# A change to a kernel

A Trainium2 kernel in raw Bass. Each change is traced through the code before it is run; then its result is given, and at the end why.

## The inputs

From the reference program:

~~~python
kernel_name = 'mk_recurrent_d1_jaxref_r8_bffde0'
_drawn_inputs = setup_inputs
def setup_inputs(seed: int=0):
    np.random.seed(seed)
    _w = jnp.asarray
    def _L0_attn_setup():
        import jax, jax.numpy as jnp
        import numpy as np
        from jax.scipy.special import logsumexp
        B, L, E = (2, 128, 128)
        H, D = (8, 64)
        N_ITERS = 20
        key = jax.random.key(seed)
        ks = jax.random.split(key, 5)
        s_in = 1.0 / np.sqrt(E)
        s_out = 1.0 / np.sqrt(H * D)
        return {'x': jax.random.normal(ks[0], (B, L, E), jnp.float32), 'Wq': jax.random.normal(ks[1], (E, H * D), jnp.float32) * s_in, 'bq': jnp.zeros((H * D,), jnp.float32), 'Wk': jax.random.normal(ks[2], (E, H * D), jnp.float32) * s_in, 'bk': jnp.zeros((H * D,), jnp.float32), 'Wv': jax.random.normal(ks[3], (E, H * D), jnp.float32) * s_in, 'bv': jnp.zeros((H * D,), jnp.float32), 'Wo': jax.random.normal(ks[4], (H * D, E), jnp.float32) * s_out, 'bo': jnp.zeros((E,), jnp.float32)}
    _L0_attn_in = _L0_attn_setup()
    def _L0_ffn_setup():
        import jax, jax.numpy as jnp
        import numpy as np
        B, N, D = (4, 256, 128)
        SPARSITY = 0.01
        key = jax.random.key(seed)
        k1, k2, k3 = jax.random.split(key, 3)
        x = jax.random.normal(k1, (B, N, D), dtype=jnp.float32)
        spatial = jax.random.normal(k2, (D, D), dtype=jnp.float32) * 0.02
        freq = jnp.fft.fft(spatial, axis=-1)
        k = int(D * SPARSITY)
        mag = jnp.abs(freq)
        kth = jax.lax.top_k(mag, k)[0][:, -1:]
        w_sparse = jnp.where(mag >= kth, freq, 0.0 + 0j)
        bias = jax.random.normal(k3, (D,), dtype=jnp.float32) * 0.01
        return {'x': x, 'w_freq_real': jnp.real(w_sparse).astype(jnp.float32), 'w_freq_imag': jnp.imag(w_sparse).astype(jnp.float32), 'bias': bias}
    _L0_ffn_in = _L0_ffn_setup()
    _d = {'L0_attn_x': _L0_attn_in['x'], 'L0_attn_Wq': _L0_attn_in['Wq'], 'L0_attn_bq': _L0_attn_in['bq'], 'L0_attn_Wk': _L0_attn_in['Wk'], 'L0_attn_bk': _L0_attn_in['bk'], 'L0_attn_Wv': _L0_attn_in['Wv'], 'L0_attn_bv': _L0_attn_in['bv'], 'L0_attn_Wo': _L0_attn_in['Wo'], 'L0_attn_bo': _L0_attn_in['bo'], 'L0_ffn_w_freq_real': _L0_ffn_in['w_freq_real'], 'L0_ffn_w_freq_imag': _L0_ffn_in['w_freq_imag'], 'L0_ffn_bias': _L0_ffn_in['bias']}
    _x0 = _d['L0_attn_x']
    _d['L0_attn_x'] = jax.random.normal(jax.random.fold_in(jax.random.key(seed), 1), (2, 1024, 128), dtype=_x0.dtype)
    del _x0
    return _d
def setup_inputs(seed=0):
    import zlib
    import numpy as np
    out = dict(_drawn_inputs(seed))
    spreads = {'L0_attn_bq': (0.0, 0.8),
     'L0_attn_bk': (0.0, 0.8),
     'L0_attn_bv': (0.0, 0.342),
     'L0_attn_bo': (0.0, 0.351)}
    factors = {'L0_ffn_bias': 8.0}
    for name, (base, spread) in spreads.items():
        noise = np.random.default_rng([zlib.crc32(name.encode()), seed]).standard_normal(out[name].shape)
        drawn = base * np.exp(spread * noise) if base else spread * noise
        out[name] = jnp.asarray(drawn.astype(out[name].dtype))
    for name, factor in factors.items():
        out[name] = (out[name] * factor).astype(out[name].dtype)
    return out
~~~

## The kernel

This version passes the check below.

~~~python
from contextlib import ExitStack
import math
import concourse.bass as bass
from concourse import mybir
F32 = mybir.dt.float32
F16 = mybir.dt.float16
BF16 = mybir.dt.bfloat16
ACT = mybir.ActivationFunctionType
ALU = mybir.AluOpType
AX = mybir.AxisListType
P = 128
B, L, E = 2, 1024, 128
H, D = 8, 64
NT = L // P
NM = B * H
ITERS = 20
HALF = ITERS // 2
EPS = 1e-5
SCALE = 1.0 / math.sqrt(D)
SHIFT = 14 * math.log(2.0)
G = 4
GW = P // G
HALF_L = L // 2
A_ROW = D
def high_halves(ap):
    return ap.bitcast(BF16)[:, 1::2]
def prologue(nc, x, wq, bq, wk, bk, wv, bv, w_re, w_im, f_bias, dft_cos, dft_sin, q_hi, q_lo, k_hi, k_lo, v_dram, g_dram):
    T = B * NT
    with ExitStack() as ctx:
        def sb(name, shape, dt=F32):
            return ctx.enter_context(nc.sbuf_tensor(name, shape, dt))
        def sem(name):
            return ctx.enter_context(nc.semaphore(name))
        x_sb = sb("p_x", [P, T, E])
        sq = sb("p_sq", [P, T, E])
        xT = sb("p_xT", [P, B * L])
        wq_sb, wk_sb, wv_sb = sb("p_wq", [P, H * D]), sb("p_wk", [P, H * D]), sb("p_wv", [P, H * D])
        bq_sb, bk_sb = sb("p_bq", [P, H // 2]), sb("p_bk", [P, H // 2])
        bv_sb, fb_sb = sb("p_bv", [P, H * D]), sb("p_fb", [P, E])
        wr, wi = sb("p_wr", [P, P]), sb("p_wi", [P, P])
        dc, ds_ = sb("p_dc", [P, P]), sb("p_ds", [P, P])
        neg_ds = sb("p_nds", [P, P])
        ar, ai = sb("p_ar", [P, P]), sb("p_ai", [P, P])
        meff = sb("p_meff", [P, P])
        ident = sb("p_id", [P, P])
        mean, var, rstd = sb("p_mean", [P, T]), sb("p_var", [P, T]), sb("p_rstd", [P, T])
        eps = sb("p_eps", [P, 1])
        hi = {n: sb(f"p_{n}h", [P, H // 2, B * L], F16) for n in "qk"}
        lo = {n: sb(f"p_{n}l", [P, H // 2, B * L], F16) for n in "qk"}
        v_sb = sb("p_v", [P, T, H * D])
        y = sb("p_y", [P, T, E])
        sig = sb("p_sig", [P, T, E])
        ps = [ctx.enter_context(nc.psum_tensor(f"p_ps{i}", [P, 512], F32)) for i in range(8)]
        x_in, w_in, c_in = sem("x_in"), sem("w_in"), sem("c_in")
        const_ready, ln_step, var_ready, std_ready = sem("const_ready"), sem("ln_step"), sem("var_ready"), sem("std_ready")
        tr_done, tr_copied = sem("tr_done"), sem("tr_copied")
        mm_done, hi_done, lo_done = sem("mm_done"), sem("hi_done"), sem("lo_done")
        f_done, f_copied = sem("f_done"), sem("f_copied")
        v_mm, v_done, y_mm, y_done, sig_done, g_done = (sem(n) for n in ("v_mm", "v_done", "y_mm", "y_done", "sig_done", "g_done"))
        written = sem("written")
        block = ctx.enter_context(nc.Block())
        QK = [(n, pair, c) for pair in range(H // 2) for n in "qk" for c in range(B * L // 512)]
        N_QK = len(QK)
        @block.sync
        def _(sp):
            sp.dma_start(x_sb[:, :, :], x.rearrange("b (t p) e -> p (b t) e", p=P)).then_inc(x_in, 16)
            for dst, src in ((dc, dft_cos), (ds_, dft_sin), (wr, w_re), (wi, w_im)):
                sp.dma_start(dst[:, :], src).then_inc(c_in, 16)
            for dst, src in ((wq_sb, wq), (wk_sb, wk), (wv_sb, wv)):
                sp.dma_start(dst[:, :], src).then_inc(w_in, 16)
            for dst, src in ((bq_sb, bq), (bk_sb, bk)):
                sp.dma_start(dst[:, :], src.rearrange("(c p) -> p c", p=P), allow_slow_non_contiguous=True).then_inc(w_in, 16)
            sp.dma_start(bv_sb[:, :], bv.rearrange("(a n) -> a n", a=1).partition_broadcast(P)).then_inc(w_in, 16)
            sp.dma_start(fb_sb[:, :], f_bias.rearrange("(a n) -> a n", a=1).partition_broadcast(P)).then_inc(w_in, 16)
            n_out = 0
            for i, (n, pair, c) in enumerate(QK):
                if c % 2 == 0:
                    continue
                b = c // 2
                sp.wait_ge(hi_done, i + 1)
                sp.wait_ge(lo_done, i + 1)
                m = b * H + 2 * pair
                for src, dst in ((hi[n], q_hi if n == "q" else k_hi), (lo[n], q_lo if n == "q" else k_lo)):
                    sp.dma_start(dst[m:m + 2].rearrange("m d t -> (m d) t"), src[:, pair, b * L:(b + 1) * L]).then_inc(written, 16)
                    n_out += 1
            for t in range(T):
                sp.wait_ge(v_done, t + 1)
                b, tb = t // NT, t % NT
                sp.dma_start(v_dram[b * H:(b + 1) * H, :, tb, :].rearrange("h p d -> p h d"),
                             v_sb[:, t, :].rearrange("p (h d) -> p h d", h=H)).then_inc(written, 16)
                n_out += 1
            sp.wait_ge(g_done, 1)
            sp.dma_start(g_dram, y[:, :, :]).then_inc(written, 16)
            sp.wait_ge(written, 16 * (n_out + 1))
        @block.gpsimd
        def _(pool):
            nc.gpsimd.memset(eps[:, :], EPS).then_inc(const_ready, 1)
            nc.gpsimd.memset(ident[:, :], 0.0).then_inc(const_ready, 1)
            pool.wait_ge(const_ready, 2)
            nc.gpsimd.affine_select(out=ident[:, :], in_=ident[:, :], compare_op=ALU.not_equal, fill=1.0,
                                    base=0, pattern=[[-1, P]], channel_multiplier=1).then_inc(const_ready, 1)
            pool.wait_ge(c_in, 64)
            nc.gpsimd.tensor_scalar(neg_ds[:, :], ds_[:, :], -1.0, None, ALU.mult).then_inc(const_ready, 1)
        @block.vector
        def _(dve):
            n = [0]
            def step(ins):
                n[0] += 1
                ins.then_inc(ln_step, 1)
                dve.wait_ge(ln_step, n[0])
            def over(ap):
                return ap.unsqueeze(2).broadcast_to([P, T, E])
            dve.wait_ge(x_in, 16)
            step(nc.vector.reduce_sum(mean[:, :], x_sb[:, :, :], axis=AX.X))
            step(nc.vector.tensor_scalar(mean[:, :], mean[:, :], 1.0 / E, None, ALU.mult))
            step(nc.vector.tensor_tensor(x_sb[:, :, :], x_sb[:, :, :], over(mean[:, :]), ALU.subtract))
            step(nc.vector.tensor_tensor(sq[:, :, :], x_sb[:, :, :], x_sb[:, :, :], ALU.mult))
            nc.vector.reduce_sum(var[:, :], sq[:, :, :], axis=AX.X).then_inc(var_ready, 1)
            dve.wait_ge(std_ready, 1)
            step(nc.vector.reciprocal(rstd[:, :], var[:, :]))
            step(nc.vector.tensor_tensor(x_sb[:, :, :], x_sb[:, :, :], over(rstd[:, :]), ALU.mult))
            for c in range(T // 4):
                dve.wait_ge(tr_done, c + 1)
                nc.vector.tensor_copy(xT[:, c * 512:(c + 1) * 512], ps[c][:, :]).then_inc(tr_copied, 1)
            dve.wait_ge(w_in, 16 * 7)
            for i, (nm, pair, c) in enumerate(QK):
                dve.wait_ge(hi_done, i + 1)
                bias = (bq_sb if nm == "q" else bk_sb)[:, pair:pair + 1]
                nc.vector.scalar_tensor_tensor(lo[nm][:, pair, c * 512:(c + 1) * 512], ps[i % 4][:, :], bias,
                                               hi[nm][:, pair, c * 512:(c + 1) * 512], ALU.add, ALU.subtract).then_inc(lo_done, 1)
            for i, dst in enumerate((ar, ai, meff)):
                dve.wait_ge(f_done, i + 1)
                nc.vector.tensor_scalar(dst[:, :], ps[4 + i][:, 0:P], 1.0 if i < 2 else 1.0 / E, None, ALU.mult).then_inc(f_copied, 1)
            for t in range(T):
                dve.wait_ge(v_mm, t + 1)
                nc.vector.tensor_tensor(v_sb[:, t, :], ps[t % 4][:, :], bv_sb[:, :], ALU.add).then_inc(v_done, 1)
            for c in range(T // 4):
                dve.wait_ge(y_mm, c + 1)
                nc.vector.tensor_tensor(y[:, 4 * c:4 * c + 4, :], ps[4 + c % 2][:, :].rearrange("p (t e) -> p t e", t=4),
                                        fb_sb[:, :].unsqueeze(1).broadcast_to([P, 4, E]), ALU.add).then_inc(y_done, 1)
            dve.wait_ge(sig_done, 1)
            nc.vector.tensor_tensor(y[:, :, :], y[:, :, :], sig[:, :, :], ALU.mult).then_inc(g_done, 1)
        @block.scalar
        def _(act):
            act.wait_ge(var_ready, 1)
            act.wait_ge(const_ready, 1)
            nc.scalar.activation(var[:, :], var[:, :], ACT.Sqrt, bias=eps[:, 0:1], scale=1.0 / E).then_inc(std_ready, 1)
            act.wait_ge(w_in, 16 * 7)
            for i, (n, pair, c) in enumerate(QK):
                act.wait_ge(mm_done, i + 1)
                bias = (bq_sb if n == "q" else bk_sb)[:, pair:pair + 1]
                nc.scalar.activation(hi[n][:, pair, c * 512:(c + 1) * 512], ps[i % 4][:, :], ACT.Identity, bias=bias).then_inc(hi_done, 1)
            act.wait_ge(y_done, T // 4)
            nc.scalar.activation(sig[:, :, :], y[:, :, :], ACT.Sigmoid).then_inc(sig_done, 1)
        @block.tensor
        def _(pe):
            pe.wait_ge(const_ready, 3)
            pe.wait_ge(std_ready, 1)
            pe.wait_ge(ln_step, 6)
            for c in range(T // 4):
                for j in range(4):
                    last = nc.tensor.transpose(ps[c][:, j * P:(j + 1) * P], x_sb[:, 4 * c + j, :], ident[:, :])
                last.then_inc(tr_done, 1)
            pe.wait_ge(tr_copied, T // 4)
            pe.wait_ge(w_in, 16 * 7)
            for i, (n, pair, c) in enumerate(QK):
                if i >= 4:
                    pe.wait_ge(lo_done, i - 3)
                w = (wq_sb if n == "q" else wk_sb)[:, pair * P:(pair + 1) * P]
                nc.tensor.matmul(ps[i % 4][:, :], w, xT[:, c * 512:(c + 1) * 512], start=True, stop=True).then_inc(mm_done, 1)
            pe.wait_ge(c_in, 64)
            pe.wait_ge(const_ready, 4)
            nc.tensor.matmul(ps[4][:, 0:P], wr[:, :], dc[:, :], start=True, stop=False)
            nc.tensor.matmul(ps[4][:, 0:P], wi[:, :], ds_[:, :], start=False, stop=True).then_inc(f_done, 1)
            nc.tensor.matmul(ps[5][:, 0:P], wi[:, :], dc[:, :], start=True, stop=False)
            nc.tensor.matmul(ps[5][:, 0:P], wr[:, :], neg_ds[:, :], start=False, stop=True).then_inc(f_done, 1)
            pe.wait_ge(f_copied, 2)
            nc.tensor.matmul(ps[6][:, 0:P], ar[:, :], dc[:, :], start=True, stop=False)
            nc.tensor.matmul(ps[6][:, 0:P], ai[:, :], neg_ds[:, :], start=False, stop=True).then_inc(f_done, 1)
            for t in range(T):
                pe.wait_ge(lo_done, N_QK)
                if t >= 4:
                    pe.wait_ge(v_done, t - 3)
                nc.tensor.matmul(ps[t % 4][:, :], xT[:, t * P:(t + 1) * P], wv_sb[:, :], start=True, stop=True).then_inc(v_mm, 1)
            pe.wait_ge(f_copied, 3)
            for c in range(T // 4):
                if c >= 2:
                    pe.wait_ge(y_done, c - 1)
                for j in range(4):
                    t = 4 * c + j
                    last = nc.tensor.matmul(ps[4 + c % 2][:, j * P:(j + 1) * P], xT[:, t * P:(t + 1) * P], meff[:, :],
                                            start=True, stop=True)
                last.then_inc(y_mm, 1)
def sinkhorn(nc, q_hi, q_lo, k_hi, k_lo, v_dram, o_dram):
    with ExitStack() as ctx:
        def sb(name, shape, dt=F32):
            return ctx.enter_context(nc.sbuf_tensor(name, shape, dt))
        def sem(name):
            return ctx.enter_context(nc.semaphore(name))
        k_jp = [sb(f"k_jp{s}", [P, NT, 2, L], F16) for s in range(3)]
        k_ip = [sb(f"k_ip{s}", [P, 2, NT, L], F16) for s in range(3)]
        q_main, q_ext = sb("q_main", [P, L], F16), sb("q_ext", [P, L], F16)
        k_main, k_ext = sb("k_main", [P, L], F16), sb("k_ext", [P, L], F16)
        vals = sb("vals", [P, NT * D])
        vals_bf = sb("vals_bf", [P, 3, NT * D], BF16)
        blocks = sb("blocks", [P, NT * GW])
        vec = {(s, side): sb(f"vec_{side}{s}", [P, NT * 3]) for s in range(3) for side in "uv"}
        ident = sb("ident", [P, P], F16)
        maxima = sb("maxima", [P, NT])
        neg_max = sb("neg_max", [P, NT], F16)
        ps_mv = {r: ctx.enter_context(nc.psum_tensor(f"ps_{r}", [P, 512], F32)) for r in "XY"}
        ps_log = [ctx.enter_context(nc.psum_tensor(f"ps_log{i}", [P, 2, 512], F32)) for i in range(2)]
        ps_row = ctx.enter_context(nc.psum_tensor("ps_row", [P, 2, 512], F32))
        init, ident_zero = sem("init"), sem("ident_zero")
        qk_in, v_in, o_out = sem("qk_in"), sem("v_in"), sem("o_out")
        mv_done = {r: sem(f"mv_done_{r}") for r in "XY"}
        chain = {r: sem(f"chain_{r}") for r in "XY"}
        vec_ready = {r: sem(f"vec_ready_{r}") for r in "XY"}
        log_ready, rows_done = sem("log_ready"), sem("rows_done")
        max_step, neg_ready, bias_ready = sem("max_step"), sem("neg_ready"), sem("bias_ready")
        row_ps, row_ready = sem("row_ps"), sem("row_ready")
        turned = sem("turned")
        exp_done, lo_done = sem("exp_done"), sem("lo_done")
        v0_exp, v0_step, v0_ready = sem("v0_exp"), sem("v0_step"), sem("v0_ready")
        w_step, w_copied, w_ready = sem("w_step"), sem("w_copied"), sem("w_ready")
        av_mm, av_sum = sem("av_mm"), sem("av_sum")
        o_ready = sem("o_ready")
        block = ctx.enter_context(nc.Block())
        def o_stage(s):
            return k_ip[s][:, 0, 0, :].bitcast(F32)
        def vec3(s, side):
            return vec[s, side][:, :].rearrange("p (t c) -> p t c", c=3)
        def vec_bf(s, side):
            return vec[s, side][:, :].bitcast(BF16).rearrange("p (t c two) -> p t c two", c=3, two=2)[:, :, :, 1]
        def slot(m_mod):
            return m_mod % 3
        def count(role, R, it, half):
            first = 2 * HALF * (R - 1) if role == "X" else 2 * HALF * R
            return first + 2 * it + half
        def role_slot(role, s):
            return slot(s + 2) if role == "X" else slot(s)
        def wait(eng, semaphore, value):
            if not isinstance(value, int) or value > 0:
                eng.wait_ge(semaphore, value)
        def rounds(eng, one_round):
            one_round(-1, 2, False, False, True, False)
            one_round(0, 0, False, True, True, False)
            one_round(1, 1, True, True, True, False)
            with eng.Fori(0, 4) as t:
                for c in range(3):
                    one_round(t * 3 + (2 + c), (2 + c) % 3, True, True, True, True)
            one_round(14, 14 % 3, True, True, True, True)
            one_round(15, 0, True, True, False, True)
            one_round(16, 1, True, False, False, True)
            one_round(17, 2, False, False, False, True)
        @block.tensor
        def _(pe):
            def product(role, R, s, it, half):
                n = count(role, R, it, half)
                ms = role_slot(role, s)
                wait(pe, vec_ready[role], n)
                if isinstance(it, int) and it == 0 and half == 0:
                    if role == "X":
                        pe.wait_ge(vec_ready["Y"], 2 * HALF * R)
                    else:
                        pe.wait_ge(v0_ready, R + 1)
                        pe.wait_ge(lo_done, 1 + NT * (R + 1))
                if isinstance(it, int) and it == 0 and half == 1 and role == "Y":
                    pe.wait_ge(turned, 16 * NT * (R + 1))
                w = vec_bf(ms, "v" if half == 0 else "u")
                for t in range(NT):
                    for h in range(2):
                        k = k_jp[ms][:, t, h, :] if half == 0 else k_ip[ms][:, h, t, :]
                        for g in range(G):
                            moving = k.rearrange("p (b g q) -> p g b q", g=G, q=GW)[:, g]
                            last = nc.tensor.matmul(ps_mv[role][GW * g:GW * g + 3, 0:NT * GW], w[:, t, :], moving,
                                                    start=(t == 0 and h == 0), stop=(t == NT - 1 and h == 1))
                last.then_inc(mv_done[role], 1)
            def row_logits(m, t, buf):
                pe.wait_ge(qk_in, 96 * (m + 1))
                pe.wait_ge(lo_done, 1 + NT * m)
                pe.wait_ge(rows_done, 2 + NT * m + t - 1)
                for f in range(2):
                    last = nc.tensor.matmul(ps_log[buf][:, f, :], q_main[0:D, bass.ts(t, P)],
                                            k_main[0:D, f * HALF_L:(f + 1) * HALF_L], start=True, stop=True)
                last.then_inc(log_ready, 1)
            def column_logits(m, t, buf):
                pe.wait_ge(row_ready, m + 1)
                pe.wait_ge(lo_done, 1 + NT * m + (t - buf))
                for f in range(2):
                    cols = slice(f * HALF_L, (f + 1) * HALF_L)
                    nc.tensor.matmul(ps_log[buf][:, f, :], k_main[:, bass.ts(t, P)], q_main[:, cols], start=True, stop=False)
                    last = nc.tensor.matmul(ps_log[buf][:, f, :], k_ext[0:A_ROW + 1, bass.ts(t, P)], q_ext[0:A_ROW + 1, cols],
                                            start=False, stop=True)
                last.then_inc(log_ready, 1)
            def shifts_as_row(m):
                pe.wait_ge(neg_ready, (NT + 1) * m + 1)
                for t in range(NT):
                    last = nc.tensor.matmul(ps_row[A_ROW:A_ROW + 1, t // 4, (t % 4) * P:(t % 4 + 1) * P], neg_max[:, t:t + 1],
                                            ident[:, :], start=True, stop=True)
                last.then_inc(row_ps, 1)
            def values(R, s, c):
                if c == 0:
                    pe.wait_ge(w_ready, R - 1)
                if c >= 2:
                    pe.wait_ge(av_sum, 4 * (R - 2) + c - 1)
                k = k_jp[slot(s + 1)]
                for i in range(2):
                    for t in range(NT):
                        for h in range(2):
                            last = nc.tensor.matmul(ps_row[:, c % 2, i * 3 * D:(i + 1) * 3 * D],
                                                    k[:, t, h, (2 * c + i) * P:(2 * c + i + 1) * P],
                                                    vals_bf[:, :, t * D:(t + 1) * D],
                                                    start=(t == 0 and h == 0), stop=(t == NT - 1 and h == 1))
                last.then_inc(av_mm, 1)
            pe.wait_ge(init, INIT)
            def one_round(R, s, has_x, has_y, builds, finishes):
                m = R + 1
                def step(it, after=lambda slot_no: None):
                    for half in range(2):
                        if has_x:
                            product("X", R, s, it, half)
                        after(2 * half)
                        if has_y:
                            product("Y", R, s, it, half)
                        after(2 * half + 1)
                step(0, lambda n: values(R, s, n) if finishes else None)
                if builds:
                    with pe.Fori(0, NT // 4) as i:
                        step(i + ROWS_IT, lambda n: row_logits(m, i * 4 + n, n % 2))
                    step(SHIFT_IT, lambda n: shifts_as_row(m) if n == 1 else None)
                if builds:
                    with pe.Fori(0, NT // 2) as i:
                        step(i + COLUMNS_IT, lambda n: column_logits(m, i * 2 + n // 2, n // 2) if n % 2 == 0 else None)
                if has_x or has_y:
                    with pe.Fori(COLUMNS_IT + NT // 2 if builds else 1, HALF) as it:
                        step(it)
            rounds(pe, one_round)
        @block.vector
        def _(dve):
            for r in "XY":
                nc.vector.memset(ps_mv[r][:, :], 0.0).then_inc(rows_done, 1)
            nc.vector.memset(k_ext[A_ROW:A_ROW + 1, :], 1.0).then_inc(lo_done, 1)
            def split(s, side, semaphore, n):
                v, bf = vec3(s, side), vec_bf(s, side)
                nc.vector.tensor_tensor(v[:, :, 1], v[:, :, 0], bf[:, :, 0], ALU.subtract).then_inc(semaphore, 1)
                dve.wait_ge(semaphore, n + 1)
                return nc.vector.tensor_tensor(v[:, :, 2], v[:, :, 1], bf[:, :, 1], ALU.subtract)
            def factor(role, R, s, it, half):
                n = count(role, R, it, half)
                side = "u" if half == 0 else "v"
                ms = role_slot(role, s)
                v = vec3(ms, side)
                tiles = blocks[:, :].rearrange("p (b r) -> p b r", r=GW)
                dve.wait_ge(mv_done[role], n + 1)
                nc.vector.transpose(tiles, ps_mv[role][:, 0:NT * GW].rearrange("p (b q) -> p b q", b=NT)).then_inc(chain[role], 1)
                dve.wait_ge(chain[role], 4 * n + 1)
                nc.vector.reduce_sum(v[:, :, 2], tiles[:, :, 0:3], axis=AX.X).then_inc(chain[role], 1)
                dve.wait_ge(chain[role], 4 * n + 2)
                nc.vector.reciprocal(v[:, :, 0], v[:, :, 2]).then_inc(chain[role], 1)
                dve.wait_ge(chain[role], 4 * n + 3)
                split(ms, side, chain[role], 4 * n + 3).then_inc(vec_ready[role], 1)
            def row_max(m, t, buf):
                dve.wait_ge(log_ready, 2 * NT * m + t + 1)
                nc.vector.reduce_max(maxima[:, bass.ts(t, 1)], ps_log[buf][:, :, :], axis=AX.XY).then_inc(rows_done, 1)
            def negate_rows(m):
                dve.wait_ge(rows_done, 2 + NT * m + NT)
                nc.vector.tensor_scalar(neg_max[:, :], maxima[:, :], -1.0, None, ALU.mult).then_inc(neg_ready, 1)
            def column_max(m, t, buf):
                col = bass.ts(t, 1)
                dve.wait_ge(log_ready, 2 * NT * m + NT + t + 1)
                nc.vector.reduce_max(maxima[:, col], ps_log[buf][:, :, :], axis=AX.XY).then_inc(max_step, 1)
                dve.wait_ge(max_step, NT * m + t + 1)
                nc.vector.tensor_scalar(neg_max[:, col], maxima[:, col], -1.0, None, ALU.mult).then_inc(neg_ready, 1)
                dve.wait_ge(neg_ready, (NT + 1) * m + t + 2)
                nc.vector.tensor_scalar(maxima[:, col], neg_max[:, col], SCALE, SHIFT, ALU.mult, ALU.add).then_inc(bias_ready, 1)
            def low_part(m, s, t, buf):
                k = k_jp[slot(s + 1)]
                dve.wait_ge(exp_done, 2 * NT * m + 2 * t + 2)
                nc.vector.tensor_tensor(k[:, bass.ds(t, 1), 1, :], ps_log[buf][:, :, :].rearrange("p f n -> p (f n)").unsqueeze(1),
                                        k[:, bass.ds(t, 1), 0, :], ALU.subtract).then_inc(lo_done, 1)
            def sum_values(R, s, c):
                o = o_stage(slot(s + 1)).rearrange("p (t d) -> p t d", d=D)
                dve.wait_ge(av_mm, 4 * (R - 2) + c + 1)
                nc.vector.reduce_sum(o[:, 2 * c:2 * c + 2, :],
                                     ps_row[:, c % 2, 0:6 * D].rearrange("p (i c d) -> p i d c", i=2, c=3),
                                     axis=AX.X).then_inc(av_sum, 1)
            def one_round(R, s, has_x, has_y, builds, finishes):
                m = R + 1
                def step(it, after=lambda slot_no: None):
                    for half in range(2):
                        if has_x:
                            factor("X", R, s, it, half)
                        after(2 * half)
                        if has_y:
                            factor("Y", R, s, it, half)
                        after(2 * half + 1)
                step(0, lambda n: sum_values(R, s, n) if finishes else None)
                if builds:
                    with dve.Fori(0, NT // 4) as i:
                        step(i + ROWS_IT, lambda n: row_max(m, i * 4 + n, n % 2))
                    negate_rows(m)
                    step(SHIFT_IT)
                if builds:
                    with dve.Fori(0, NT // 2) as i:
                        step(i + COLUMNS_IT, lambda n: (low_part(m, s, i * 2 + n // 2, n // 2) if n % 2 else
                                                   column_max(m, i * 2 + n // 2, n // 2)))
                    dve.wait_ge(v0_exp, m + 1)
                    split(slot(s + 1), "v", v0_step, m).then_inc(v0_ready, 1)
                if has_x or has_y:
                    with dve.Fori(COLUMNS_IT + NT // 2 if builds else 1, HALF) as it:
                        step(it)
            rounds(dve, one_round)
        @block.scalar
        def _(act):
            def exponentials(m, s, t, buf):
                k = k_jp[slot(s + 1)]
                logits = ps_log[buf][:, :, :].rearrange("p f n -> p (f n)")
                bias = maxima[:, bass.ds(t, 1)]
                act.wait_ge(bias_ready, NT * m + t + 1)
                nc.scalar.activation(k[:, bass.ds(t, 1), 0, :], logits.unsqueeze(1), ACT.Exp, bias=bias, scale=SCALE).then_inc(exp_done, 1)
                nc.scalar.activation(logits, logits, ACT.Exp, bias=bias, scale=SCALE).then_inc(exp_done, 1)
            act.wait_ge(init, INIT)
            def one_round(R, s, has_x, has_y, builds, finishes):
                m = R + 1
                if finishes:
                    for c in range(2):
                        act.wait_ge(w_step, 2 * (R - 2) + c + 1)
                        nc.scalar.activation(vals_bf[:, c, :], vals[:, :], ACT.Copy).then_inc(w_copied, 1)
                if not builds:
                    return
                act.wait_ge(row_ps, m + 1)
                nc.scalar.activation(q_ext[A_ROW:A_ROW + 1, :], ps_row[A_ROW:A_ROW + 1, :, :].rearrange("p f n -> p (f n)"), ACT.Copy)\
                    .then_inc(row_ready, 1)
                wait(act, av_mm, 4 * (m - 2) if not isinstance(m, int) or m >= 3 else 0)
                wait(act, turned, 16 * NT * (m - 2) if not isinstance(m, int) or m >= 3 else 0)
                with act.Fori(0, NT // 2) as i:
                    for j in range(2):
                        exponentials(m, s, i * 2 + j, j)
                nc.scalar.activation(vec3(slot(s + 1), "v")[:, :, 0], neg_max[:, :], ACT.Exp, scale=-SCALE).then_inc(v0_exp, 1)
            rounds(act, one_round)
        @block.gpsimd
        def _(pool):
            nc.gpsimd.memset(ident[:, :], 0.0).then_inc(ident_zero, 1)
            pool.wait_ge(ident_zero, 1)
            nc.gpsimd.affine_select(out=ident[:, :], in_=ident[:, :], compare_op=ALU.not_equal, fill=1.0,
                                    base=0, pattern=[[-1, P]], channel_multiplier=1).then_inc(init, 1)
            def one_round(R, s, has_x, has_y, builds, finishes):
                if not finishes:
                    return
                ms = slot(s + 1)
                pool.wait_ge(vec_ready["X"], 2 * HALF * (R - 1))
                pool.wait_ge(v_in, 16 * (R - 1))
                v = vec3(ms, "v")[:, :, 0].unsqueeze(2).broadcast_to([P, NT, D])
                first = vals[:, :].rearrange("p (t d) -> p t d", d=D)
                nc.gpsimd.tensor_tensor(first, first, v, ALU.mult).then_inc(w_step, 1)
                pool.wait_ge(w_copied, 2 * (R - 2) + 1)
                nc.gpsimd.tensor_tensor(vals[:, :], vals[:, :], vals_bf[:, 0, :], ALU.subtract).then_inc(w_step, 1)
                pool.wait_ge(w_copied, 2 * (R - 2) + 2)
                nc.gpsimd.tensor_tensor(vals_bf[:, 2, :], vals[:, :], vals_bf[:, 1, :], ALU.subtract).then_inc(w_ready, 1)
                o = o_stage(ms).rearrange("p (t d) -> p t d", d=D)
                u = vec3(ms, "u")[:, :, 0].unsqueeze(2).broadcast_to([P, NT, D])
                pool.wait_ge(av_sum, 4 * (R - 1))
                nc.gpsimd.tensor_tensor(o, o, u, ALU.mult).then_inc(o_ready, 1)
            rounds(pool, one_round)
        @block.sync
        def _(sp):
            sp.wait_ge(init, INIT)
            def one_round(R, s, has_x, has_y, builds, finishes):
                m = R + 1
                if builds:
                    wait(sp, log_ready, 2 * NT * m)
                    for dst, src in ((q_main[0:D, :], q_hi), (q_main[D:P, :], q_lo), (q_ext[0:D, :], q_hi),
                                     (k_main[0:D, :], k_hi), (k_main[D:P, :], k_hi), (k_ext[0:D, :], k_lo)):
                        sp.dma_start(dst.unsqueeze(1), src[bass.ds(m, 1)].rearrange("m d t -> d m t")).then_inc(qk_in, 16)
                if finishes:
                    sp.wait_ge(av_mm, 4 * (R - 1))
                if has_x:
                    sp.dma_start(vals[:, :].unsqueeze(1),
                                 v_dram[bass.ds(R - 1, 1)].rearrange("m p t d -> p m (t d)")).then_inc(v_in, 16)
                if finishes:
                    sp.wait_ge(o_ready, R - 1)
                    o = o_stage(slot(s + 1))
                    sp.dma_start(o_dram[bass.ds(R - 2, 1)].rearrange("m p t d -> p m (t d)"), o.unsqueeze(1)).then_inc(o_out, 16)
                if builds:
                    if finishes:
                        sp.wait_ge(o_out, 16 * (R - 1))
                    for t in range(NT):
                        sp.wait_ge(lo_done, 1 + NT * m + t + 1)
                        sp.dma_start_transpose(k_ip[slot(s + 1)][:, :, :, t * P:(t + 1) * P].rearrange("p h t n -> p (h t) n"),
                                               k_jp[slot(s + 1)][:, t, :, :].rearrange("p h n -> p (h n)")).then_inc(turned, 16)
            for R in range(-1, NM + 2):
                one_round(R, R % 3, 1 <= R <= NM, 0 <= R < NM, R + 1 < NM, R >= 2)
            sp.wait_ge(o_out, 16 * NM)
ROWS_IT, SHIFT_IT, COLUMNS_IT = 1, 3, 4
INIT = 1
def epilogue(nc, x, wo, bo, o_dram, g_dram, out):
    T = B * NT
    with ExitStack() as ctx:
        def sb(name, shape, dt=F32):
            return ctx.enter_context(nc.sbuf_tensor(name, shape, dt))
        def sem(name):
            return ctx.enter_context(nc.semaphore(name))
        o_sb = sb("e_o", [P, B, NT, H * D])
        oT = sb("e_oT", [P, 2, 512])
        wo_sb = sb("e_wo", [P, H // 2, E])
        bo_sb = sb("e_bo", [P, E])
        x_sb, g_sb, y = sb("e_x", [P, T, E]), sb("e_g", [P, T, E]), sb("e_y", [P, T, E])
        ident = sb("e_id", [P, P])
        ps_t = [ctx.enter_context(nc.psum_tensor(f"e_pt{i}", [P, 512], F32)) for i in range(2)]
        ps_y = [ctx.enter_context(nc.psum_tensor(f"e_py{i}", [P, 512], F32)) for i in range(2)]
        o_in, w_in, xg_in, written = [sem("o_in0"), sem("o_in1")], sem("w_in"), sem("xg_in"), sem("written")
        id_step, tr_done, tr_copied, y_mm, y_done, y_step = (sem(n) for n in ("id_step", "tr_done", "tr_copied", "y_mm", "y_done", "y_step"))
        block = ctx.enter_context(nc.Block())
        out_v = out.rearrange("b (t p) e -> p (b t) e", p=P)
        @block.sync
        def _(sp):
            for b in range(B):
                for h in range(H):
                    sp.dma_start(o_sb[:, b, :, h * D:(h + 1) * D], o_dram[b * H + h]).then_inc(o_in[b], 16)
            sp.dma_start(wo_sb[:, :, :], wo.rearrange("(c p) e -> p c e", p=P)).then_inc(w_in, 16)
            sp.dma_start(bo_sb[:, :], bo.rearrange("(a n) -> a n", a=1).partition_broadcast(P)).then_inc(w_in, 16)
            sp.dma_start(x_sb[:, :, :], x.rearrange("b (t p) e -> p (b t) e", p=P)).then_inc(xg_in, 16)
            sp.dma_start(g_sb[:, :, :], g_dram).then_inc(xg_in, 16)
            for c in range(T // 4):
                sp.wait_ge(y_done, c + 1)
                sp.dma_start(out_v[:, 4 * c:4 * c + 4, :], y[:, 4 * c:4 * c + 4, :]).then_inc(written, 16)
            sp.wait_ge(written, 16 * (T // 4))
        @block.gpsimd
        def _(pool):
            nc.gpsimd.memset(ident[:, :], 0.0).then_inc(id_step, 1)
            pool.wait_ge(id_step, 1)
            nc.gpsimd.affine_select(out=ident[:, :], in_=ident[:, :], compare_op=ALU.not_equal, fill=1.0,
                                    base=0, pattern=[[-1, P]], channel_multiplier=1).then_inc(id_step, 1)
        @block.tensor
        def _(pe):
            pe.wait_ge(id_step, 2)
            pe.wait_ge(w_in, 32)
            def project(t):
                pe.wait_ge(tr_copied, t + 1)
                if t >= 8 and t % 4 == 0:
                    pe.wait_ge(y_done, t // 4 - 1)
                for pair in range(H // 2):
                    last = nc.tensor.matmul(ps_y[t // 4 % 2][:, (t % 4) * P:(t % 4 + 1) * P], oT[:, t % 2, pair * P:(pair + 1) * P],
                                            wo_sb[:, pair, :], start=(pair == 0), stop=(pair == H // 2 - 1))
                last.then_inc(y_mm, 1)
            for t in range(T):
                b, tb = t // NT, t % NT
                pe.wait_ge(o_in[b], 16 * H)
                if t >= 2:
                    pe.wait_ge(tr_copied, t - 1)
                for pair in range(H // 2):
                    last = nc.tensor.transpose(ps_t[t % 2][:, pair * P:(pair + 1) * P],
                                               o_sb[:, b, tb, pair * P:(pair + 1) * P], ident[:, :])
                last.then_inc(tr_done, 1)
                if t:
                    project(t - 1)
            project(T - 1)
        @block.scalar
        def _(act):
            for t in range(T):
                act.wait_ge(tr_done, t + 1)
                if t >= 2:
                    act.wait_ge(y_mm, t - 1)
                nc.scalar.activation(oT[:, t % 2, :], ps_t[t % 2][:, :], ACT.Copy).then_inc(tr_copied, 1)
        @block.vector
        def _(dve):
            n = 0
            dve.wait_ge(xg_in, 32)
            dve.wait_ge(w_in, 32)
            for c in range(T // 4):
                part = slice(4 * c, 4 * c + 4)
                dve.wait_ge(y_mm, 4 * c + 4)
                nc.vector.tensor_tensor(y[:, part, :], ps_y[c % 2][:, :].rearrange("p (t e) -> p t e", t=4),
                                        bo_sb[:, :].unsqueeze(1).broadcast_to([P, 4, E]), ALU.add).then_inc(y_step, 1)
                dve.wait_ge(y_step, 2 * c + 1)
                nc.vector.tensor_tensor(y[:, part, :], y[:, part, :], g_sb[:, part, :], ALU.mult).then_inc(y_step, 1)
                dve.wait_ge(y_step, 2 * c + 2)
                nc.vector.tensor_tensor(y[:, part, :], y[:, part, :], x_sb[:, part, :], ALU.add).then_inc(y_done, 1)
def build(nc, a, out):
    def scratch(name, shape, dt):
        return nc.dram_tensor(name, shape, dt, kind="Internal").ap()
    q_hi, q_lo, k_hi, k_lo = (scratch(n, [NM, D, L], F16) for n in ("q_hi", "q_lo", "k_hi", "k_lo"))
    v_dram = scratch("v_scratch", [NM, P, NT, D], F32)
    o_dram = scratch("o_scratch", [NM, P, NT, D], F32)
    g_dram = scratch("g_scratch", [P, B * NT, E], F32)
    prologue(nc, a["L0_attn_x"], a["L0_attn_Wq"], a["L0_attn_bq"], a["L0_attn_Wk"], a["L0_attn_bk"], a["L0_attn_Wv"], a["L0_attn_bv"],
             a["L0_ffn_w_freq_real"], a["L0_ffn_w_freq_imag"], a["L0_ffn_bias"], a["dft_cos"], a["dft_sin"],
             q_hi, q_lo, k_hi, k_lo, v_dram, g_dram)
    sinkhorn(nc, q_hi, q_lo, k_hi, k_lo, v_dram, o_dram)
    epilogue(nc, a["L0_attn_x"], a["L0_attn_Wo"], a["L0_attn_bo"], o_dram, g_dram, out)
_INS = ["L0_attn_x", "L0_attn_Wq", "L0_attn_bq", "L0_attn_Wk", "L0_attn_bk", "L0_attn_Wv", "L0_attn_bv", "L0_attn_Wo", "L0_attn_bo",
        "L0_ffn_w_freq_real", "L0_ffn_w_freq_imag", "L0_ffn_bias"]
def kernel(**inputs):
    import numpy as _np
    import concourse.bacc as _bacc
    from concourse import mybir as _mybir
    from concourse.bass_utils import run_bass_kernel_spmd as _run
    nc = _bacc.Bacc("TRN2", target_bir_lowering=False, num_devices=1)
    arrays = {name: _np.ascontiguousarray(inputs[name]) for name in _INS}
    turn = 2.0 * _np.pi * (_np.outer(_np.arange(E), _np.arange(E)) % E) / E
    arrays["dft_cos"] = _np.cos(turn).astype(_np.float32)
    arrays["dft_sin"] = _np.sin(turn).astype(_np.float32)
    aps = {name: nc.dram_tensor(f"in_{name}", a.shape, _mybir.dt.from_np(a.dtype), kind="ExternalInput").ap() for name, a in arrays.items()}
    out = nc.dram_tensor("out_0", (B, L, E), _mybir.dt.float32, kind="ExternalOutput").ap()
    build(nc, aps, out)
    r = _run(nc, [{f"in_{name}": a for name, a in arrays.items()}], core_ids=[0])
    return r.results[0]["out_0"]
~~~

## The check

Each version is built for the chip and then run in the instruction-level simulator with its race detector on. The run must end, and the outputs must be finite and agree with the reference within bounds. A version can fail by a data race, a semaphore race, a deadlock, NaN or inf, wrong values, a read of memory that it has not written, or a refusal by the build. The simulator fills memory that was never written with NaN and refuses most reads of bytes that still belong to an earlier tile.

## Change 1, to the kernel above

~~~diff
--- before.py
+++ after.py
@@ -203,10 +203,9 @@
         k_main, k_ext = sb("k_main", [P, L], F16), sb("k_ext", [P, L], F16)
         vals = sb("vals", [P, NT * D])
         vals_bf = sb("vals_bf", [P, 3, NT * D], BF16)
-        blocks = sb("blocks", [P, NT * GW])
+        blocks = sb("blocks", [P, 2 * NT * GW])
         vec = {(s, side): sb(f"vec_{side}{s}", [P, NT * 3]) for s in range(3) for side in "uv"}
         ident = sb("ident", [P, P], F16)
-        maxima = sb("maxima", [P, NT])
         neg_max = sb("neg_max", [P, NT], F16)
         ps_mv = {r: ctx.enter_context(nc.psum_tensor(f"ps_{r}", [P, 512], F32)) for r in "XY"}
         ps_log = [ctx.enter_context(nc.psum_tensor(f"ps_log{i}", [P, 2, 512], F32)) for i in range(2)]
@@ -230,6 +229,8 @@
             return k_ip[s][:, 0, 0, :].bitcast(F32)
         def vec3(s, side):
             return vec[s, side][:, :].rearrange("p (t c) -> p t c", c=3)
+        def maxima(s, t):
+            return vec3(slot(s + 1), "v")[:, t, 1]
         def vec_bf(s, side):
             return vec[s, side][:, :].bitcast(BF16).rearrange("p (t c two) -> p t c two", c=3, two=2)[:, :, :, 1]
         def slot(m_mod):
@@ -268,13 +269,18 @@
                 if isinstance(it, int) and it == 0 and half == 1 and role == "Y":
                     pe.wait_ge(turned, 16 * NT * (R + 1))
                 w = vec_bf(ms, "v" if half == 0 else "u")
-                for t in range(NT):
+                for pair in range(NT // 2):
                     for h in range(2):
-                        k = k_jp[ms][:, t, h, :] if half == 0 else k_ip[ms][:, h, t, :]
-                        for g in range(G):
-                            moving = k.rearrange("p (b g q) -> p g b q", g=G, q=GW)[:, g]
-                            last = nc.tensor.matmul(ps_mv[role][GW * g:GW * g + 3, 0:NT * GW], w[:, t, :], moving,
-                                                    start=(t == 0 and h == 0), stop=(t == NT - 1 and h == 1))
+                        for odd in range(2):
+                            t = 2 * pair + odd
+                            k = k_jp[ms][:, t, h, :] if half == 0 else k_ip[ms][:, h, t, :]
+                            for run in range(2):
+                                moving = k.rearrange("p (b c r q) -> p r c b q", c=2, r=2, q=GW)[:, run]
+                                if odd:
+                                    moving = moving[:, ::-1]
+                                g = GW * (2 * odd + run)
+                                last = nc.tensor.matmul(ps_mv[role][g:g + 3, :], w[:, t, :], moving,
+                                                        start=(pair == 0 and h == 0), stop=(pair == NT // 2 - 1 and h == 1))
                 last.then_inc(mv_done[role], 1)
             def row_logits(m, t, buf):
                 pe.wait_ge(qk_in, 96 * (m + 1))
@@ -324,16 +330,23 @@
                         if has_y:
                             product("Y", R, s, it, half)
                         after(2 * half + 1)
-                step(0, lambda n: values(R, s, n) if finishes else None)
-                if builds:
-                    with pe.Fori(0, NT // 4) as i:
-                        step(i + ROWS_IT, lambda n: row_logits(m, i * 4 + n, n % 2))
-                    step(SHIFT_IT, lambda n: shifts_as_row(m) if n == 1 else None)
+                def between(it, n):
+                    at = 4 * it + n
+                    if finishes and at in VALUES_AT:
+                        values(R, s, VALUES_AT.index(at))
+                    if builds and at in ROWS_AT:
+                        for t in (0, 1):
+                            row_logits(m, 2 * ROWS_AT.index(at) + t, t)
+                    if builds and at == SHIFT_AT:
+                        shifts_as_row(m)
+                for it in range(BUILD_IT):
+                    step(it, lambda n: between(it, n))
                 if builds:
                     with pe.Fori(0, NT // 2) as i:
-                        step(i + COLUMNS_IT, lambda n: column_logits(m, i * 2 + n // 2, n // 2) if n % 2 == 0 else None)
-                if has_x or has_y:
-                    with pe.Fori(COLUMNS_IT + NT // 2 if builds else 1, HALF) as it:
+                        for j in range(2):
+                            step(i * 2 + (BUILD_IT + j), lambda n: column_logits(m, i * 2 + j, j) if n == 0 else None)
+                elif has_x or has_y:
+                    with pe.Fori(BUILD_IT, HALF) as it:
                         step(it)
             rounds(pe, one_round)
         @block.vector
@@ -351,29 +364,36 @@
                 side = "u" if half == 0 else "v"
                 ms = role_slot(role, s)
                 v = vec3(ms, side)
-                tiles = blocks[:, :].rearrange("p (b r) -> p b r", r=GW)
+                tiles = blocks[:, :].rearrange("p (c b r) -> p c b r", c=2, b=NT)
+                low, high = slice(0, P // 2), slice(P // 2, P)
+                done = CHAIN * n
                 dve.wait_ge(mv_done[role], n + 1)
-                nc.vector.transpose(tiles, ps_mv[role][:, 0:NT * GW].rearrange("p (b q) -> p b q", b=NT)).then_inc(chain[role], 1)
-                dve.wait_ge(chain[role], 4 * n + 1)
-                nc.vector.reduce_sum(v[:, :, 2], tiles[:, :, 0:3], axis=AX.X).then_inc(chain[role], 1)
-                dve.wait_ge(chain[role], 4 * n + 2)
-                nc.vector.reciprocal(v[:, :, 0], v[:, :, 2]).then_inc(chain[role], 1)
-                dve.wait_ge(chain[role], 4 * n + 3)
-                split(ms, side, chain[role], 4 * n + 3).then_inc(vec_ready[role], 1)
-            def row_max(m, t, buf):
+                nc.vector.transpose(blocks[:, :].rearrange("p (b r) -> p b r", r=GW), ps_mv[role][:, :].rearrange("p (b q) -> p b q", q=GW))\
+                    .then_inc(chain[role], 1)
+                dve.wait_ge(chain[role], done + 1)
+                nc.vector.reduce_sum(v[:, :, 1], tiles[:, 0, :, 0:3], axis=AX.X).then_inc(chain[role], 1)
+                nc.vector.reduce_sum(v[low, :, 2], tiles[high, 1, :, 0:3], axis=AX.X).then_inc(chain[role], 1)
+                nc.vector.reduce_sum(v[high, :, 2], tiles[low, 1, :, 0:3], axis=AX.X).then_inc(chain[role], 1)
+                dve.wait_ge(chain[role], done + 4)
+                nc.vector.tensor_tensor(v[:, :, 0], v[:, :, 1], v[:, :, 2], ALU.add).then_inc(chain[role], 1)
+                dve.wait_ge(chain[role], done + 5)
+                nc.vector.reciprocal(v[:, :, 0], v[:, :, 0]).then_inc(chain[role], 1)
+                dve.wait_ge(chain[role], done + 6)
+                split(ms, side, chain[role], done + 6).then_inc(vec_ready[role], 1)
+            def row_max(m, s, t, buf):
                 dve.wait_ge(log_ready, 2 * NT * m + t + 1)
-                nc.vector.reduce_max(maxima[:, bass.ts(t, 1)], ps_log[buf][:, :, :], axis=AX.XY).then_inc(rows_done, 1)
-            def negate_rows(m):
+                nc.vector.reduce_max(maxima(s, bass.ds(t, 1)), ps_log[buf][:, :, :], axis=AX.XY).then_inc(rows_done, 1)
+            def negate_rows(m, s):
                 dve.wait_ge(rows_done, 2 + NT * m + NT)
-                nc.vector.tensor_scalar(neg_max[:, :], maxima[:, :], -1.0, None, ALU.mult).then_inc(neg_ready, 1)
-            def column_max(m, t, buf):
+                nc.vector.tensor_scalar(neg_max[:, :], maxima(s, slice(None)), -1.0, None, ALU.mult).then_inc(neg_ready, 1)
+            def column_max(m, s, t, buf):
                 col = bass.ts(t, 1)
                 dve.wait_ge(log_ready, 2 * NT * m + NT + t + 1)
-                nc.vector.reduce_max(maxima[:, col], ps_log[buf][:, :, :], axis=AX.XY).then_inc(max_step, 1)
+                nc.vector.reduce_max(maxima(s, col), ps_log[buf][:, :, :], axis=AX.XY).then_inc(max_step, 1)
                 dve.wait_ge(max_step, NT * m + t + 1)
-                nc.vector.tensor_scalar(neg_max[:, col], maxima[:, col], -1.0, None, ALU.mult).then_inc(neg_ready, 1)
+                nc.vector.tensor_scalar(neg_max[:, col], maxima(s, col), -1.0, None, ALU.mult).then_inc(neg_ready, 1)
                 dve.wait_ge(neg_ready, (NT + 1) * m + t + 2)
-                nc.vector.tensor_scalar(maxima[:, col], neg_max[:, col], SCALE, SHIFT, ALU.mult, ALU.add).then_inc(bias_ready, 1)
+                nc.vector.tensor_scalar(maxima(s, col), neg_max[:, col], SCALE, SHIFT, ALU.mult, ALU.add).then_inc(bias_ready, 1)
             def low_part(m, s, t, buf):
                 k = k_jp[slot(s + 1)]
                 dve.wait_ge(exp_done, 2 * NT * m + 2 * t + 2)
@@ -395,20 +415,28 @@
                         if has_y:
                             factor("Y", R, s, it, half)
                         after(2 * half + 1)
-                step(0, lambda n: sum_values(R, s, n) if finishes else None)
-                if builds:
-                    with dve.Fori(0, NT // 4) as i:
-                        step(i + ROWS_IT, lambda n: row_max(m, i * 4 + n, n % 2))
-                    negate_rows(m)
-                    step(SHIFT_IT)
+                def between(it, n):
+                    at = 4 * it + n
+                    if finishes and at in VALUES_AT:
+                        sum_values(R, s, VALUES_AT.index(at))
+                    if builds and at in ROWS_AT:
+                        for t in (0, 1):
+                            row_max(m, s, 2 * ROWS_AT.index(at) + t, t)
+                        if at == ROWS_AT[-1]:
+                            negate_rows(m, s)
+                    if finishes and at == SHIFT_AT:
+                        dve.wait_ge(o_ready, R - 1)
+                for it in range(BUILD_IT):
+                    step(it, lambda n: between(it, n))
                 if builds:
                     with dve.Fori(0, NT // 2) as i:
-                        step(i + COLUMNS_IT, lambda n: (low_part(m, s, i * 2 + n // 2, n // 2) if n % 2 else
-                                                   column_max(m, i * 2 + n // 2, n // 2)))
+                        for j in range(2):
+                            step(i * 2 + (BUILD_IT + j), lambda n: column_max(m, s, i * 2 + j, j) if n == 0 else
+                                 low_part(m, s, i * 2 + j, j) if n == 2 else None)
                     dve.wait_ge(v0_exp, m + 1)
                     split(slot(s + 1), "v", v0_step, m).then_inc(v0_ready, 1)
-                if has_x or has_y:
-                    with dve.Fori(COLUMNS_IT + NT // 2 if builds else 1, HALF) as it:
+                elif has_x or has_y:
+                    with dve.Fori(BUILD_IT, HALF) as it:
                         step(it)
             rounds(dve, one_round)
         @block.scalar
@@ -416,7 +444,7 @@
             def exponentials(m, s, t, buf):
                 k = k_jp[slot(s + 1)]
                 logits = ps_log[buf][:, :, :].rearrange("p f n -> p (f n)")
-                bias = maxima[:, bass.ds(t, 1)]
+                bias = maxima(s, bass.ds(t, 1))
                 act.wait_ge(bias_ready, NT * m + t + 1)
                 nc.scalar.activation(k[:, bass.ds(t, 1), 0, :], logits.unsqueeze(1), ACT.Exp, bias=bias, scale=SCALE).then_inc(exp_done, 1)
                 nc.scalar.activation(logits, logits, ACT.Exp, bias=bias, scale=SCALE).then_inc(exp_done, 1)
@@ -492,7 +520,11 @@
             for R in range(-1, NM + 2):
                 one_round(R, R % 3, 1 <= R <= NM, 0 <= R < NM, R + 1 < NM, R >= 2)
             sp.wait_ge(o_out, 16 * NM)
-ROWS_IT, SHIFT_IT, COLUMNS_IT = 1, 3, 4
+CHAIN = 7
+VALUES_AT = (1, 2, 3, 4)
+ROWS_AT = (2, 3, 4, 5)
+SHIFT_AT = 6
+BUILD_IT = HALF - NT
 INIT = 1
 def epilogue(nc, x, wo, bo, o_dram, g_dram, out):
     T = B * NT
~~~

### Trace

1. Hunks in order.
- `blocks` doubles to 512 fp32 columns; the `maxima` tile is removed.
- `maxima(s, t)` now aliases column 1 of `vec[slot(s+1), "v"]`.
- `product`: t splits into pair and odd; outputs `ps_mv[role][g:g+3, :]`, 512 columns, g = 0, 32, 64, 96; odd t reverses the moving c axis.
- PE `one_round`: `values` at positions 1-4, `row_logits` pairs at 2-5, `shifts_as_row` at 6; `column_logits` once per iteration 2..9.
- `factor`: wider transpose, three reduces, an add; `chain` stride `CHAIN`.
- `row_max`, `negate_rows`, `column_max` use the alias.
- DVE `one_round` mirrors PE and gains `wait_ge(o_ready, R - 1)` at position 6.
- ACT bias uses the alias. `BUILD_IT` = 10 − 8 = 2.

2. SBUF space, bytes per partition, old version: k_jp 98304, k_ip 98304, four q/k tiles 8192, vals 2048, vals_bf 3072, blocks 1024, vec 576, ident 256, maxima 32, neg_max 16: 211824. New: +1024 − 32 = 212816. The Trainium skill, page "SBUF — State Buffer", gives 224 KiB less 16 KiB scratch, about 212992. With `neg_max` padded to 32 the total is 212832, about the whole of it. It fits, narrowly.

3. `product` mapping. Column index = 128b + 64c + 32r + q. Even t writes quadrant `run`, slot order c = 0, 1; odd t writes quadrant 2+run, order c = 1, 0. After the 32×32 block transpose, first half: quadrant 0 holds even (c0,r0), 1 even (c0,r1), 2 odd (c1,r0), 3 odd (c1,r1), matching partition 64c+32r+q. Second half: quadrants 0,1 hold even c1, quadrants 2,3 odd c0. `v[low,:,2]` takes `tiles[high,1]` (odd c0) and `v[high,:,2]` takes `tiles[low,1]` (even c1). Each partition gets even plus odd. `start` fires at pair 0, h 0 once per quadrant; the Trainium skill, page "PSUM — Partial Sum Buffer", states the clear covers the bank only on quadrants written. 512 fp32 is one bank. The memset covers `ps_mv[r][:, :]`, so rows 3-31 are defined. The Trainium skill does not say whether a negative middle step on the moving operand, or a reduce from partition 64 into partition 0, is accepted.

4. `chain` count: transpose 1, reduces 2-4, add 5, reciprocal 6, first `split` op 7. `split` waits done+7; stride 7 agrees. The next transpose of the same role overwrites `blocks` after done+4 was waited; the other role's reduces are covered by its own done+4 wait on DVE.

5. The alias against earlier users of slot(s+1). Matrix R−2 held that slot as X in round R−1. PE's last "v" read there is iteration 9 half 0, covered by DVE's `mv_done` wait. The last `split` write to column 1 is waited through done+7. Of "v" Pool reads only `vec3(ms, "v")[:, :, 0]`, other bytes; the closing `split` instruction writes column 2, also other bytes, and its read of column 1 is covered by the next `factor`'s `chain` waits. The first read of each column follows `reduce_max` by `rows_done` or `max_step`. The final `split` overwrites column 1 after `v0_exp` m+1, which ACT raises after its bias reads. ACT's write of column 0 follows `wait(act, av_mm, 4*(m-2))`, behind `w_ready`, behind Pool's read. Closed.

6. Cycle among positions 1-6, round R=2, m=3, s=2. `values` c0 waits `w_ready` 1: Pool needs `vec_ready["X"]` 20 and `v_in` 16, both from round 1. c2 waits `av_sum` 1, given by DVE at position 1. `row_logits` waits `qk_in` 384: SP issues those loads first in its round, after `log_ready` 48. Round 2's first-issued waits on `rows_done`: t=0 needs 2+24−1 = 25; t=1 needs 26; t=2 needs 27 (row 0 done); t=3 needs 28. Does t=2 overwriting buffer 0 and t=3 overwriting buffer 1 follow their readers? Rows 0 and 1 give 27 and 28; yes. t=7 needs 32, row 5 done. `ps_log` at t=0 is free by `lo_done` 25.

7. `ps_row`. `shifts_as_row` at 6 overwrites partition 64 of both banks after `values` c3 at 4. It waits `neg_ready` 28, raised by `negate_rows` at DVE position 5, after `rows_done` 34; the reduces for c2, c3 are earlier DVE engine instructions, and DVE's queue is in order. Next round's `values` against ACT's copy out of `ps_row`: `column_logits` waited `row_ready` m+1. Closed. DVE's wait on `o_ready` 1 needs `av_sum` 4, given at position 4. It orders Pool's read of "u" before Y's rewrite next round.

8. Column phase. `column_logits` waits `lo_done` 1+8m+(t−buf). t=2, m=3: 27, low parts 0 and 1 done; low_part 1 runs at iteration 3, n=2, needing only `exp_done` from bias t=1. t=3: 27 covers t=1, the last user of buffer 1. t=7: 31 covers t=5. `log_ready` order per m remains 8 rows then 8 columns.

9. Does `turned` close a cycle? Y's wait `turned` 128(R+1) at iteration 0 half 1 needs the previous round's transposes, gated by `lo_done` (all in that round) and `o_out`, behind `o_ready`, behind `av_sum` at position 4. Y's iteration 0 half 0 needs `v0_ready` R+1, raised after DVE's loop, after ACT's loop. All come from round R−1. In SP round 2, `av_mm` 4 is met at position 4, and `v_in` is needed only in round 3.

10. `k_jp[slot(s+1)]` rewrite: ACT waits `av_mm` 4(m−2) = 4 at m=3, all `values` reads done. `neg_max`: `negate_rows(m)` overwrites what ACT's v0 exponential of m−1 read; DVE waited `v0_exp` m at the previous round's end. `column_max` t=0 overwrites what `shifts_as_row` read; `log_ready` 57 comes from a later PE matmul. q/k reload waits `log_ready` 16m, the last column matmul.

11. Iteration counts. Both engines run iterations 0-1 unrolled and 2-9 in loops: i*2+2+j gives 2..9. `isinstance(it, int) and it == 0` still holds. Rounds 15 and 16 use `Fori(2, 10)`; round 17 runs only `values` at 1-4, with `av_sum` waits 61, 62 met in step. `vec_ready` in `product`: X at R=1 n=0 waits Y 20; Y round 0 raises 20.

12. Bias read: `exponentials` t reads column 1 at element t after `bias_ready` 8m+t+1 while DVE writes element t+1, twelve bytes away, disjoint.

13. Weighing. No wait cycle, miscount or unordered overlap was found. Open points are build acceptance of the reversed operand and partition-shifted reduces, and the narrow SBUF margin. The riskiest new access is the alias write into `vec` column 1 while Pool reads column 0, separated by bytes, with ACT's column-0 write closed by `wait(act, av_mm, ...)`. The forecast is a pass.

Verdict before the run: it passes the check (chance of passing: 66 in 100).

### Result

The version passed the check.

## Why change 1 passed

A near version failed with a data race:

~~~text
RaceCondition: Single-core race (core 0)
WRITE(vec_u0) without proper synchronization with prior op READ(vec_u0) which is Pool instruction #15, but this WRITE is only synchronized with Pool instructions through #14.
Prior Instruction I-9985 :  PL TensorTensor wait:S[av_sum]>=R[Pool_tmp_9982] out=[dt.float32@k_ip0_set:[[8192, 128], [1, 512]]] in=[dt.float32@k_ip0_set:[[8192, 128], [1, 512]], dt.float32@vec_u0_set:[[24, 128], [3, 8], [0, 64]]] op=AluOpType.mult  update:S[o_ready]++1
[cut]
~~~

From that version to this one:

~~~diff
--- before.py
+++ after.py
@@ -425,4 +425,6 @@
                         if at == ROWS_AT[-1]:
                             negate_rows(m, s)
+                    if finishes and at == SHIFT_AT:
+                        dve.wait_ge(o_ready, R - 1)
                 for it in range(BUILD_IT):
                     step(it, lambda n: between(it, n))
~~~

The weakest place is the "u" vector of `slot(s + 1)`. In a finishing round R, Pool's last instruction, `nc.gpsimd.tensor_tensor(o, o, u, ALU.mult).then_inc(o_ready, 1)`, reads `vec3(ms, "u")[:, :, 0]`. In round R+1 that slot is Y's, and `factor` at iteration 0, half 0 rewrites column 0. The rule, from the message: a write must be ordered by semaphores after another engine's earlier read of those bytes.

Before the change the order ran through `w_ready`. In round R+1 `values` with c = 0 stood at position 0, before Y's first `product`, and waited for the `w_ready` that Pool raises in round R+1, later in its queue than the multiply of round R; DVE's `factor` then waited on `mv_done`. `VALUES_AT = (1, 2, 3, 4)` moves that wait behind Y's half 0. The path through SP does not replace it, since PE's `turned` wait comes only at half 1.

The added `dve.wait_ge(o_ready, R - 1)` at `SHIFT_AT` closes it directly. It cannot hang: `o_ready` needs `av_sum` 4(R−1), which DVE raises at position 4, before 6.

The near version lacks that line. I-9985 is the Pool multiply reading `vec_u0` and raising `o_ready`; the writer is cut from the message, but in the code only `factor` writes a "u" vector, and the first such write to that slot after the read is Y's in the next round. On a chip a late Pool read would scale the output by the wrong u (not run).

The trace in hindsight. The forecast was right. Step 7 decided it: `o_ready` "orders Pool's read of "u" before Y's rewrite next round". Step 13 ranked the `maxima` alias as riskiest; the near run points to the "u" rewrite.

Step 6 holds: t=2 waits 27 (its buffer's reader, row 0) and t=3 waits 28; no count is wrong. Steps 12 and 13 describe overlaps in time that the code does not allow. Step 12 has ACT read element t "while DVE writes element t+1", but `low_part` t waits on `exp_done` for both exponentials of t before DVE reaches `column_max` t+1. Step 13 has the alias write happen "while Pool reads column 0", but `row_max` at position 2 follows `sum_values` at position 1, which waits on `av_mm`, behind `w_ready`, behind that read.

Step 2 rested on guessed padding and a limit of about 208 KiB. The pass settles that the build accepts the space, the reversed moving operand and the partition-shifted reduces; it settles nothing about the chip.

To carry over. When a round's schedule is rearranged in a kernel with rotating slots, list every other engine's last read of a slot's vectors and find the wait that puts it before the slot's first rewrite in the next round.
